# A change to a kernel

A Trainium2 kernel in raw Bass. Each change is traced through the code before it is run; then its result is given, and at the end why.

## The inputs

The reference program's inputs, by name, type and shape:

~~~text
x: float32 [32, 64, 128]
ctx_1024: float32 [32, 64, 128]
fside_Bx16xSxS2_0: float32 [32, 16, 64, 64]
L0_xattn_Wq1: float32 [16, 128, 8]
L0_xattn_Wk1: float32 [16, 128, 8]
L0_xattn_Wv1: float32 [16, 128, 8]
L0_xattn_Wq2: float32 [16, 128, 8]
L0_xattn_Wk2: float32 [16, 128, 8]
L0_xattn_Wv2: float32 [16, 128, 8]
L0_xattn_ln1_g: float32 [128]
L0_xattn_ln1_b: float32 [128]
L0_xattn_ln2_g: float32 [128]
L0_xattn_ln2_b: float32 [128]
L0_xattn_ln3_g: float32 [128]
L0_xattn_ln3_b: float32 [128]
L0_xattn_fc1_w: float32 [128, 128]
L0_xattn_fc1_b: float32 [128]
L0_xattn_fc2_w: float32 [128, 128]
L0_xattn_fc2_b: float32 [128]
L1_xattn_wq: float32 [128, 1024]
L1_xattn_bq: float32 [1024]
L1_xattn_wk: float32 [128, 1024]
L1_xattn_bk: float32 [1024]
L1_xattn_wv: float32 [128, 1024]
L1_xattn_bv: float32 [1024]
L1_xattn_wo: float32 [1024, 128]
L1_xattn_bo: float32 [128]
L1_xattn_ln_g: float32 [128]
L1_xattn_ln_b: float32 [128]
~~~

## The kernel

This version passes the check below.

~~~python
from contextlib import ExitStack
import numpy as np
import concourse.bass as bass
from concourse import mybir
F32 = mybir.dt.float32
BF16 = mybir.dt.bfloat16
F32R = mybir.dt.float32r
ALU = mybir.AluOpType
ACT = mybir.ActivationFunctionType
AX = mybir.AxisListType
P = 128
B, S, D, H = 32, 64, 128, 16
PAIRS = B // 2
DK0 = D // H
DK1 = 64
HD = H * DK1
J = H // 2
HALF = H * S // 2
EPS0, EPS1 = 1e-5, 1e-6
BIG = -1e30
SLOT = 16
CONST = dict(ident=P, blockones=P, hmask=H, vmask=P, row1=1, power=1, eps0=1, eps1=1)
def constants():
    p = np.arange(P)
    c = {
        "ident": np.eye(P),
        "blockones": p[:, None] // S == p[None] // S,
        "hmask": p[:, None] // DK0 == np.arange(H)[None],
        "vmask": p[:, None] // S == (np.arange(P)[None] // DK0) % 2,
        "row1": p[:, None] % S + 1,
        "power": np.full((P, 1), -0.5),
        "eps0": np.full((P, 1), EPS0),
        "eps1": np.full((P, 1), EPS1),
    }
    return np.concatenate([c[k].astype(np.float32) for k in CONST], axis=1)
def bass_two_blocks(nc, consts, columns, x, xT, ctxn, ctxT, fs, Wq1, Wk1, Wv1, Wq2, Wk2, Wv2, fc1T, fc2T,
                    vecs, fc1b, wq, wk, wvT, wo, bq, bk, bv, out):
    with ExitStack() as stack:
        def sb(name, shape, dt=F32):
            return stack.enter_context(nc.sbuf_tensor(name, shape, dt))
        def ps(name):
            return stack.enter_context(nc.psum_tensor(name, [P, HALF], F32))
        def sem(name):
            return stack.enter_context(nc.semaphore(name))
        cst = sb("cst", [P, sum(CONST.values())])
        at, cut = {}, 0
        for k, w in CONST.items():
            at[k] = cst[:, cut:cut + w]
            cut += w
        ident = at["ident"]
        bones = sb("bones", [P, P], BF16)
        bigid = sb("bigid", [P, P], BF16)
        iota_f, iota = sb("iota_f", [P, S * H]), sb("iota", [P, S, H], BF16)
        W = {}
        for n in ("Wq1", "Wk1", "Wv1", "Wq2", "Wk2", "Wv2", "fc1T", "fc2T"):
            W[n] = sb(n + "_sb", [P, P])
        wq_sb, wk_sb = sb("wq_sb", [P, HD]), sb("wk_sb", [P, HD])
        wvT_sb, wo_sb = sb("wvT_sb", [P, J, D]), sb("wo_sb", [P, J, D])
        wvo_hi, wvo_lo = sb("wvo_hi", [P, 2, J, D], F32R), sb("wvo_lo", [P, 2, J, D], F32R)
        VEC = ("ln1_g", "ln1_b", "ln2_g", "ln2_b", "ln3_g", "ln3_b", "ln_g", "ln_b", "bo", "fc2_b")
        vec_sb = sb("vec_sb", [P, len(VEC), D])
        vec = {n: vec_sb[:, k, :] for k, n in enumerate(VEC)}
        fc1b_sb = sb("fc1b_sb", [P, 1])
        bq_sb, bk_sb, bv_sb = (sb(n, [P, J]) for n in ("bq_sb", "bk_sb", "bv_sb"))
        bq8 = sb("bq8", [P, J])
        obias = sb("obias", [P, D])
        w_self, w_columns, w_block0, w_block1, w_fold = (
            sem(n) for n in ("w_self", "w_columns", "w_block0", "w_block1", "w_fold"))
        ready, zeroed = sem("ready"), sem("zeroed")
        bvo_ready, wvo_ready, wvo_high, wvo_split = (
            sem(n) for n in ("bvo_ready", "wvo_ready", "wvo_high", "wvo_split"))
        class Chain:
            pass
        def attention(name):
            a = Chain()
            a.E, a.X = ps(name + "_E"), ps(name + "_X")
            a.qk = sb(name + "_qk", [P, 2, P])
            a.kblk = sb(name + "_kblk", [P, H, P])
            a.q0 = sb(name + "_q0", [P, 2, H])
            a.nz = sb(name + "_nz", [P, H], BF16)
            a.thr = sb(name + "_thr", [P, H], BF16)
            a.lenpos = sb(name + "_lenpos", [P, H])
            a.mask = sb(name + "_mask", [P, S, H], BF16)
            a.mx = sb(name + "_mx", [P, H])
            a.S = sb(name + "_S", [P, H * S])
            a.V = sb(name + "_V", [P, 2, H, SLOT])
            a.PT = sb(name + "_PT", [P, H * S])
            a.zT = sb(name + "_zT", [P, 2, P])
            a.den = sb(name + "_den", [P, H])
            a.rd = sb(name + "_rd", [P, H])
            a.zn = sb(name + "_zn", [P, D])
            a.s_qkv = sem(name + "_qkv")
            a.s_qk = sem(name + "_qk")
            a.s_q0 = sem(name + "_q0")
            a.s_v = sem(name + "_v")
            a.s_kblk = sem(name + "_kblk")
            a.s_e0 = sem(name + "_e0")
            a.s_nz = sem(name + "_nz")
            a.s_cnt = sem(name + "_cnt")
            a.s_thr = sem(name + "_thr")
            a.s_mask = sem(name + "_mask")
            a.s_e = sem(name + "_e")
            a.s_max = sem(name + "_max")
            a.s_sub = sem(name + "_sub")
            a.s_p = sem(name + "_p")
            a.s_pt = sem(name + "_pt")
            a.s_pts = sem(name + "_pts")
            a.s_zt = sem(name + "_zt")
            a.s_zts = sem(name + "_zts")
            a.s_z = sem(name + "_z")
            a.s_zn = sem(name + "_zn")
            return a
        def norm(name, g, b, eps, out_ap):
            l = Chain()
            l.y = sb(name + "_y", [P, D])
            l.st = sb(name + "_st", [P, 6])
            l.mv = sb(name + "_mv", [P, 2])
            l.ve = sb(name + "_ve", [P, 1])
            l.rstd = sb(name + "_rstd", [P, 1])
            l.xh = sb(name + "_xh", [P, D])
            l.xg = sb(name + "_xg", [P, D])
            l.g, l.b, l.eps, l.out = vec[g], vec[b], eps, out_ap
            l.s_y, l.s_st, l.s_rstd, l.s_xh, l.s_xg, l.s_out = (
                sem(name + "_" + s) for s in ("y", "st", "rstd", "xh", "xg", "out"))
            return l
        h1 = sb("h1", [P, D + 1])
        h2 = sb("h2", [P, D])
        x2 = sb("x2", [P, D])
        osb = sb("osb", [P, D])
        A, Bc = attention("A"), attention("B")
        L1 = norm("L1", "ln1_g", "ln1_b", "eps0", h1[:, 0:D])
        L2 = norm("L2", "ln2_g", "ln2_b", "eps0", x2[:])
        L3 = norm("L3", "ln3_g", "ln3_b", "eps0", h2[:])
        L4 = norm("L4", "ln_g", "ln_b", "eps1", osb[:])
        A.xT, A.xn, A.am = sb("A_xT", [P, P]), sb("A_xn", [P, D]), sb("A_am", [P, 1])
        s_xTl, s_xnl, s_m0 = sem("s_xTl"), sem("s_xnl"), sem("s_m0")
        x1r = sb("x1r", [P, D + 1])
        cn, cm, xc = sb("cn", [P, D]), sb("cm", [P, D]), sb("xc", [P, 2, P])
        am1, m1 = sb("am1", [P, 1]), sb("m1", [P, 1])
        x2T, hT, ffn = sb("x2T", [P, P]), sb("hT", [P, P]), sb("ffn", [P, D])
        s_cnl, s_h1c, s_cm, s_xt, s_xts = (sem(n) for n in ("s_cnl", "s_h1c", "s_cm", "s_xt", "s_xts"))
        s_f1, s_f1s, s_f2, s_f2s, s_f3, s_ffn = (sem(n) for n in ("s_f1", "s_f1s", "s_f2", "s_f2s", "s_f3", "s_ffn"))
        C = Chain()
        C.E, C.X = [ps("C_E0"), ps("C_E1")], [ps("C_X0"), ps("C_X1")]
        cT, f = sb("cT", [P, P]), sb("f", [P, H, S])
        kst, Kz = sb("kst", [P, J, P]), sb("Kz", [P, 2, J, P])
        cT_hi, cT_lo = sb("cT_hi", [P, P], F32R), sb("cT_lo", [P, P], F32R)
        vst, VW = sb("vst", [P, 2, J, D]), sb("VW", [P, 2, J, D])
        x3T, x3r, qT = sb("x3T", [P, P]), sb("x3r", [P, D]), sb("qT", [P, J, P])
        Sc, Pc = sb("Sc", [P, H * S]), sb("Pc", [P, H * S])
        mxc, denc, rdc = sb("mxc", [P, H]), sb("denc", [P, H]), sb("rdc", [P, H])
        PTc = sb("PTc", [P, H * S])
        C.s_cTl = sem("C_cTl")
        C.s_fl = sem("C_fl")
        C.s_k = sem("C_k")
        C.s_ks = sem("C_ks")
        C.s_kz = sem("C_kz")
        C.s_v = sem("C_v")
        C.s_vs = sem("C_vs")
        C.s_vz = sem("C_vz")
        C.s_chi = sem("C_chi")
        C.s_clo = sem("C_clo")
        C.s_x3t = sem("C_x3t")
        C.s_x3ts = sem("C_x3ts")
        C.s_x3r = sem("C_x3r")
        C.s_q = sem("C_q")
        C.s_qs = sem("C_qs")
        C.s_e = sem("C_e")
        C.s_s = sem("C_s")
        C.s_max = sem("C_max")
        C.s_sub = sem("C_sub")
        C.s_p = sem("C_p")
        C.s_den = sem("C_den")
        C.s_rd = sem("C_rd")
        C.s_nrm = sem("C_nrm")
        C.s_pt = sem("C_pt")
        C.s_pts = sem("C_pts")
        C.s_o = sem("C_o")
        s_st = sem("s_stored")
        passed, sp_passed = sem("passed"), sem("sp_passed")
        def first_pair(n):
            return isinstance(n, int) and n == 0
        def second_pair(n):
            return isinstance(n, int) and n == 1
        def reused(n):
            return not isinstance(n, int) or n > 0
        def heads(ap):
            return ap.rearrange("p (h t) -> p h t", t=S)
        def run(eng, steps, body_counts):
            first, last = body_counts
            def body(i):
                for chain, step, ahead in ORDER:
                    fn = steps.get(chain + "." + step)
                    n = i + ahead
                    if fn and not (isinstance(n, int) and not 0 <= n < PAIRS):
                        fn(n)
            for i in range(-AHEAD, first):
                body(i)
            with eng.Fori(first, last) as i:
                body(i)
            for i in range(last, PAIRS):
                body(i)
        ENG = (1, PAIRS - AHEAD)
        SPR = (1, PAIRS - AHEAD - 1)
        block = stack.enter_context(nc.Block())
        @block.sync
        def _(sp):
            def pair(ap, n):
                return ap[bass.ds(n * P, P), :]
            def load_x(n):
                if reused(n):
                    sp.wait_ge(A.s_qkv, n)
                sp.dma_start(A.xT[:], xT[:, bass.ds(n * P, P)]).then_inc(s_xTl, 16)
                if reused(n):
                    sp.wait_ge(L1.s_y, n)
                sp.dma_start(A.xn[:], pair(x, n)).then_inc(s_xnl, 16)
            def load_cn(n):
                if reused(n):
                    sp.wait_ge(s_cm, 3 * n)
                sp.dma_start(cn[:], pair(ctxn, n)).then_inc(s_cnl, 16)
            def load_c(n):
                if reused(n):
                    sp.wait_ge(C.s_v, 4 * n)
                    sp.sem_inc(sp_passed, 1)
                sp.dma_start(cT[:], ctxT[:, bass.ds(n * P, P)]).then_inc(C.s_cTl, 16)
            def load_f(n):
                if reused(n):
                    sp.wait_ge(C.s_s, 2 * n)
                sp.dma_start(f[:].rearrange("p h t -> p (h t)"), pair(fs, n)).then_inc(C.s_fl, 16)
            load_x(0)
            for n, ap in (("Wq1", Wq1), ("Wk1", Wk1), ("Wv1", Wv1)):
                sp.dma_start(W[n][:], ap).then_inc(w_self, 16)
            sp.dma_start(cst[:], consts).then_inc(w_self, 16)
            sp.dma_start(iota_f[:], columns.to_broadcast([P, S * H])).then_inc(w_columns, 16)
            for n, ap in (("Wq2", Wq2), ("Wk2", Wk2), ("Wv2", Wv2), ("fc1T", fc1T), ("fc2T", fc2T)):
                sp.dma_start(W[n][:], ap).then_inc(w_block0, 16)
            sp.dma_start(vec_sb[:], vecs.rearrange("(o v) d -> o v d", o=1).to_broadcast([P, len(VEC), D])
                         ).then_inc(w_block0, 16)
            sp.dma_start(fc1b_sb[:], fc1b).then_inc(w_block0, 16)
            load_cn(0)
            for t, ap in ((bq_sb, bq), (bk_sb, bk), (bv_sb, bv)):
                sp.dma_start(t[:], ap).then_inc(w_block0, 16)
            for t, ap in ((wvT_sb, wvT), (wo_sb, wo)):
                sp.dma_start(t[:], ap.rearrange("(j p) d -> p j d", p=P)).then_inc(w_fold, 16)
            for t, ap in ((wk_sb, wk), (wq_sb, wq)):
                sp.dma_start(t[:], ap).then_inc(w_block1, 16)
            load_c(0)
            load_f(0)
            def next_pair(load):
                def step(n):
                    if isinstance(n, int) and n + 1 >= PAIRS:
                        return
                    load(n + 1)
                return step
            def kz(n):
                sp.wait_ge(C.s_ks, 2 * n + 2)
                if reused(n):
                    sp.wait_ge(C.s_e, 2 * n)
                if first_pair(n):
                    sp.wait_ge(zeroed, 1)
                for hl in range(2):
                    r = slice(64 * hl, 64 * hl + 64)
                    sp.dma_start(Kz[r, hl], kst[r]).then_inc(C.s_kz, 16)
            def vz(n):
                if reused(n):
                    sp.wait_ge(C.s_o, 2 * n)
                sp.wait_ge(C.s_vs, 4 * n + 4)
                for hl in range(2):
                    for b in range(2):
                        sp.dma_start(VW[S * hl:S * hl + S, b], vst[S * b:S * b + S, hl]).then_inc(C.s_vz, 16)
            def store(n):
                sp.wait_ge(L4.s_out, n + 1)
                sp.dma_start(pair(out, n), osb[:]).then_inc(s_st, 16)
            run(sp, {"A.loadx": next_pair(load_x), "B.loadc": next_pair(load_cn), "C.loadc": next_pair(load_c),
                     "C.loadf": next_pair(load_f), "C.kz": kz, "C.vz": vz, "C.store": store}, SPR)
            sp.wait_ge(s_st, 16 * PAIRS)
        @block.tensor
        def _(pe):
            mm, tr = nc.tensor.matmul, nc.tensor.transpose
            def fold_weights():
                pe.wait_ge(w_fold, 16 * 2)
                for hl in range(2):
                    r = slice(DK1 * hl, DK1 * hl + DK1)
                    for j in range(J):
                        bank = (C.X, C.E)[hl][j // 4]
                        last = mm(bank[:, (j % 4) * P:(j % 4 + 1) * P], wvT_sb[r, j], wo_sb[r, j], start=True,
                                  stop=True)
                last.then_inc(wvo_ready, 1)
            def qkv(a, wqkv, xq, xkv):
                def step(n):
                    if a is A:
                        pe.wait_ge(s_xTl, 16 * n + 16)
                        if reused(n):
                            pe.wait_ge(A.s_zn, 3 * n)
                    else:
                        pe.wait_ge(s_xts, n + 1)
                        if first_pair(n):
                            pe.wait_ge(w_block0, 16 * 10)
                    mm(a.X[:, 0:P], wqkv[0][:], xq, start=True, stop=True)
                    mm(a.X[:, P:2 * P], wqkv[1][:], xkv, start=True, stop=True)
                    for b in range(2):
                        for r in range(2):
                            last = mm(a.X[S * r:S * r + S, (2 + b) * P:(3 + b) * P], xkv[:, S * b:S * b + S],
                                      wqkv[2][:], start=True, stop=True)
                    last.then_inc(a.s_qkv, 1)
                    if a is A and second_pair(n):
                        fold_weights()
                return step
            def e0(a):
                def step(n):
                    pe.wait_ge(a.s_q0, 2 * n + 2)
                    if reused(n):
                        pe.wait_ge(a.s_zts, n)
                    for b in range(2):
                        last = mm(a.E[S * b:S * b + S, 0:H], a.qk[:, 1, S * b:S * b + S], a.q0[:, b], start=True,
                                  stop=True)
                    last.then_inc(a.s_e0, 1)
                return step
            def cnt(a):
                def step(n):
                    pe.wait_ge(a.s_nz, n + 1)
                    mm(a.E[:, H:2 * H], bones[:], a.nz[:], start=True, stop=True).then_inc(a.s_cnt, 1)
                return step
            def energy(a, hf):
                def step(n):
                    pe.wait_ge(a.s_kblk, 2 * n + 1 + hf)
                    if hf == 0:
                        pe.wait_ge(a.s_thr, 2 * n + 2)
                    else:
                        pe.wait_ge(a.s_sub, 2 * n + 1)
                    for b in range(2):
                        mm(a.E[S * b:S * b + S, :], a.qk[:, 0, S * b:S * b + S],
                           a.kblk[:, 8 * hf:8 * hf + 8, S * b:S * b + S], start=True, stop=False,
                           skip_group_check=True)
                    pe.wait_ge(a.s_mask, n + 1)
                    mm(a.E[:, :], bigid[:], a.mask[:, :, 8 * hf:8 * hf + 8].rearrange("p t h -> p h t"),
                       start=False, stop=True, skip_group_check=True).then_inc(a.s_e, 1)
                return step
            def pt(a, hf):
                def step(n):
                    pe.wait_ge(a.s_p, 2 * n + 1 + hf)
                    if hf == 0:
                        pe.wait_ge(a.s_v, 2 * n + 2)
                    else:
                        pe.wait_ge(a.s_pts, 2 * n + 1)
                    for j in range(4):
                        last = tr(a.X[:, j * P:(j + 1) * P], a.S[:, (4 * hf + j) * P:(4 * hf + j + 1) * P], ident)
                    last.then_inc(a.s_pt, 1)
                return step
            def pv(a, hf):
                def step(n):
                    pe.wait_ge(a.s_pts, 2 * n + 1 + hf)
                    pe.wait_ge(a.s_sub, 2 * n + 2)
                    for j in range(4 * hf, 4 * hf + 4):
                        for b in range(2):
                            q = 32 * (j % 4)
                            c = (j // 4) * P + S * b
                            last = mm(a.E[q:q + 32, c:c + S], a.V[:, b, 2 * j:2 * j + 2].rearrange("p a c -> p (a c)"),
                                      a.PT[:, j * P + S * b:j * P + S * b + S], start=True, stop=True)
                    last.then_inc(a.s_zt, 1)
                return step
            def z(a):
                def step(n):
                    pe.wait_ge(a.s_zts, n + 1)
                    for c in range(2):
                        last = tr(a.X[:, c * P:(c + 1) * P], a.zT[:, c], ident)
                    last.then_inc(a.s_z, 1)
                return step
            def b_tr(n):
                pe.wait_ge(s_cm, 3 * n + 3)
                if reused(n):
                    pe.wait_ge(s_ffn, n)
                tr(Bc.X[:, 0:P], x1r[:, 0:D], ident)
                tr(Bc.X[:, P:2 * P], cm[:], ident).then_inc(s_xt, 1)
            def f1(n):
                pe.wait_ge(L2.s_out, n + 1)
                tr(Bc.X[:, 0:P], x2[:], ident).then_inc(s_f1, 1)
            def f2(n):
                pe.wait_ge(s_f1s, n + 1)
                mm(Bc.E[:, 0:P], W["fc1T"][:], x2T[:], start=True, stop=True).then_inc(s_f2, 1)
            def f3(n):
                pe.wait_ge(s_f2s, n + 1)
                mm(Bc.X[:, 0:P], hT[:], W["fc2T"][:], start=True, stop=True).then_inc(s_f3, 1)
            def c_k(g):
                def step(n):
                    if g == 0:
                        pe.wait_ge(C.s_cTl, 16 * n + 16)
                    if g == 0 and first_pair(n):
                        pe.wait_ge(w_block0, 16 * 10)
                        pe.wait_ge(wvo_split, 4)
                        for j in range(J):
                            last = mm(C.E[0][:, 0:D], bv_sb[:, j:j + 1].to_broadcast([P, P]), wo_sb[:, j],
                                      start=(j == 0), stop=(j == J - 1))
                        last.then_inc(bvo_ready, 1)
                        pe.wait_ge(w_block1, 16 * 2)
                    if reused(n):
                        pe.wait_ge(C.s_vs, 4 * n)
                    for j in range(4):
                        c = (4 * g + j) * P
                        last = mm(C.X[g][:, j * P:(j + 1) * P], wk_sb[:, c:c + P], cT[:], start=True, stop=True)
                    last.then_inc(C.s_k, 1)
                return step
            def c_v(m):
                hl, q = m // 2, m % 2
                def step(n):
                    pe.wait_ge(C.s_clo, n + 1)
                    if hl == 0:
                        pe.wait_ge(C.s_ks, 2 * n + 1 + q)
                    else:
                        pe.wait_ge(C.s_vs, 4 * n + 1 + q)
                    hi, lo = (w[:, hl, 4 * q:4 * q + 4].rearrange("p j d -> p (j d)") for w in (wvo_hi, wvo_lo))
                    mm(C.X[q][:, :], cT_hi[:], hi, start=True, stop=False)
                    mm(C.X[q][:, :], cT_hi[:], lo, start=False, stop=False)
                    mm(C.X[q][:, :], cT_lo[:], hi, start=False, stop=True).then_inc(C.s_v, 1)
                return step
            def c_x3t(n):
                pe.wait_ge(L3.s_out, n + 1)
                if reused(n):
                    pe.wait_ge(L4.s_y, n)
                if first_pair(n):
                    pe.wait_ge(bvo_ready, 2)
                tr(C.E[0][:, 0:P], h2[:], ident).then_inc(C.s_x3t, 1)
            def c_q(g):
                def step(n):
                    pe.wait_ge(C.s_x3ts, n + 1)
                    for j in range(4):
                        c = (4 * g + j) * P
                        last = mm(C.E[g][:, j * P:(j + 1) * P], wq_sb[:, c:c + P], x3T[:], start=True, stop=True)
                    last.then_inc(C.s_q, 1)
                return step
            def c_e(g):
                def step(n):
                    pe.wait_ge(C.s_qs, 2 * n + 1 + g)
                    if g == 0:
                        pe.wait_ge(C.s_kz, 32 * n + 32)
                    for j in range(4):
                        for b in range(2):
                            last = mm(C.E[g][S * b:S * b + S, j * P:(j + 1) * P], qT[:, 4 * g + j, S * b:S * b + S],
                                      Kz[:, :, 4 * g + j, S * b:S * b + S], start=True, stop=True)
                    last.then_inc(C.s_e, 1)
                return step
            def c_pt(g):
                def step(n):
                    pe.wait_ge(C.s_nrm, 2 * n + 1 + g)
                    for j in range(4):
                        c = (4 * g + j) * P
                        last = tr(C.E[g][:, j * P:(j + 1) * P], Pc[:, c:c + P], ident)
                    last.then_inc(C.s_pt, 1)
                return step
            def c_o(g):
                def step(n):
                    pe.wait_ge(C.s_pts, 2 * n + 1 + g)
                    if g == 0:
                        pe.wait_ge(C.s_vz, 64 * n + 64)
                    for j in range(4 * g, 4 * g + 4):
                        for b in range(2):
                            c = j * P + S * b
                            last = mm(C.E[0][S * b:S * b + S, 0:D], PTc[:, c:c + S], VW[:, b, j],
                                      start=(j == 0), stop=(j == J - 1), skip_group_check=True)
                    last.then_inc(C.s_o, 1)
                return step
            steps = {"B.tr": b_tr, "B.f1": f1, "B.f2": f2, "B.f3": f3, "C.x3t": c_x3t,
                     "A.qkv": qkv(A, [W[n] for n in ("Wq1", "Wk1", "Wv1")], A.xT[:], A.xT[:]),
                     "B.qkv": qkv(Bc, [W[n] for n in ("Wq2", "Wk2", "Wv2")], xc[:, 0], xc[:, 1])}
            for g in range(2):
                steps |= {f"C.k_{g}": c_k(g), f"C.v_{g}": c_v(g), f"C.v_{g + 2}": c_v(g + 2),
                          f"C.q_{g}": c_q(g), f"C.e_{g}": c_e(g), f"C.pt_{g}": c_pt(g), f"C.o_{g}": c_o(g)}
            for nm, a in (("A", A), ("B", Bc)):
                steps |= {nm + ".e0": e0(a), nm + ".cnt": cnt(a), nm + ".e_0": energy(a, 0), nm + ".e_1": energy(a, 1),
                          nm + ".pt_0": pt(a, 0), nm + ".pt_1": pt(a, 1),
                          nm + ".pv_0": pv(a, 0), nm + ".pv_1": pv(a, 1), nm + ".z": z(a)}
            pe.wait_ge(w_self, 16 * 4)
            run(pe, steps, ENG)
        @block.scalar
        def _(act):
            def copy_folded():
                act.wait_ge(wvo_ready, 1)
                for hl in range(2):
                    for q in range(2):
                        act.copy(wvo_hi[:, hl, 4 * q:4 * q + 4].rearrange("p j d -> p (j d)"),
                                 (C.X, C.E)[hl][q][:, :]).then_inc(wvo_high, 1)
            def qk(a):
                def step(n):
                    act.wait_ge(a.s_qkv, n + 1)
                    act.copy(a.qk[:].rearrange("p a c -> p (a c)"), a.X[:, 0:2 * P]).then_inc(a.s_qk, 1)
                    if a is A and second_pair(n):
                        copy_folded()
                return step
            def exp(a, hf):
                def step(n):
                    act.wait_ge(a.s_sub, 2 * n + 1 + hf)
                    v = a.S[:, hf * HALF:(hf + 1) * HALF]
                    act.activation(v, v, ACT.Exp, scale=float(DK0) ** -0.5).then_inc(a.s_p, 1)
                return step
            def pts(a, hf):
                def step(n):
                    act.wait_ge(a.s_pt, 2 * n + 1 + hf)
                    act.copy(a.PT[:, hf * HALF:(hf + 1) * HALF], a.X[:, :]).then_inc(a.s_pts, 1)
                return step
            def zts(a):
                def step(n):
                    act.wait_ge(a.s_zt, 2 * n + 2)
                    act.copy(a.zT[:].rearrange("p a c -> p (a c)"), a.E[:, 0:2 * P]).then_inc(a.s_zts, 1)
                return step
            def h1c(n):
                act.wait_ge(L1.s_out, n + 1)
                act.wait_ge(s_m0, 2 * n + 2)
                if reused(n):
                    act.wait_ge(L3.s_y, n)
                act.copy(x1r[:], h1[:]).then_inc(s_h1c, 1)
            def xts(n):
                act.wait_ge(s_xt, n + 1)
                act.copy(xc[:].rearrange("p a c -> p (a c)"), Bc.X[:, 0:2 * P]).then_inc(s_xts, 1)
            def f1s(n):
                act.wait_ge(s_f1, n + 1)
                act.copy(x2T[:], Bc.X[:, 0:P]).then_inc(s_f1s, 1)
            def f2s(n):
                act.wait_ge(s_f2, n + 1)
                if first_pair(n):
                    act.wait_ge(w_block0, 16 * 10)
                act.activation(hT[:], Bc.E[:, 0:P], ACT.Relu, bias=fc1b_sb[:, 0:1]).then_inc(s_f2s, 1)
            def chi(n):
                act.wait_ge(C.s_cTl, 16 * n + 16)
                if reused(n):
                    act.wait_ge(C.s_v, 4 * n)
                act.copy(cT_hi[:], cT[:]).then_inc(C.s_chi, 1)
            def vs(m):
                hl, q = m // 2, m % 2
                def step(n):
                    act.wait_ge(C.s_v, 4 * n + 1 + m)
                    if m == 0 and reused(n):
                        act.wait_ge(C.s_vz, 64 * n)
                    act.copy(vst[:, hl, 4 * q:4 * q + 4].rearrange("p j d -> p (j d)"), C.X[q][:, :]
                             ).then_inc(C.s_vs, 1)
                return step
            def x3ts(n):
                act.wait_ge(C.s_x3t, n + 1)
                act.copy(x3T[:], C.E[0][:, 0:P]).then_inc(C.s_x3ts, 1)
            def qs(g):
                def step(n):
                    act.wait_ge(C.s_q, 2 * n + 1 + g)
                    for j in range(4):
                        last = act.activation(qT[:, 4 * g + j], C.E[g][:, j * P:(j + 1) * P], ACT.Identity,
                                              bias=bq8[:, 4 * g + j:4 * g + j + 1], scale=float(DK1) ** -0.5)
                    last.then_inc(C.s_qs, 1)
                return step
            def c_exp(g):
                def step(n):
                    act.wait_ge(C.s_sub, 2 * n + 1 + g)
                    act.activation(Pc[:, g * HALF:(g + 1) * HALF], Sc[:, g * HALF:(g + 1) * HALF],
                                   ACT.Exp).then_inc(C.s_p, 1)
                return step
            def c_pts(g):
                def step(n):
                    act.wait_ge(C.s_pt, 2 * n + 1 + g)
                    act.copy(PTc[:, g * HALF:(g + 1) * HALF], C.E[g][:, :]).then_inc(C.s_pts, 1)
                return step
            steps = {"B.h1c": h1c, "B.xts": xts, "B.f1s": f1s, "B.f2s": f2s, "C.x3ts": x3ts, "C.chi": chi}
            for nm, a in (("A", A), ("B", Bc)):
                steps |= {nm + ".qk": qk(a), nm + ".exp_0": exp(a, 0), nm + ".exp_1": exp(a, 1),
                          nm + ".pts_0": pts(a, 0), nm + ".pts_1": pts(a, 1), nm + ".zts": zts(a)}
            for g in range(2):
                steps |= {f"C.vs_{g}": vs(g), f"C.vs_{g + 2}": vs(g + 2), f"C.qs_{g}": qs(g),
                          f"C.exp_{g}": c_exp(g), f"C.pts_{g}": c_pts(g)}
            run(act, steps, ENG)
        @block.vector
        def _(dve):
            tt, ts = dve.tensor_tensor, dve.tensor_scalar
            dve.memset(A.V[:], 0.0).then_inc(ready, 1)
            dve.memset(Bc.V[:], 0.0).then_inc(ready, 1)
            dve.wait_ge(w_self, 16 * 4)
            dve.wait_ge(ready, 2)
            for a in (A, Bc):
                dve.tensor_copy(a.V[:, :, :, DK0:DK0 + 1].rearrange("p b (j l) o -> p (b j) (l o)", l=2),
                                at["vmask"].rearrange("p (j l k) -> p j l k", l=2, k=DK0)[:, :, :, 0]
                                [:, 0:1].to_broadcast([P, 2 * J, 2]))
            dve.tensor_copy(bones[:], at["blockones"])
            ts(bigid[:], ident, BIG, None, ALU.mult)
            dve.wait_ge(w_columns, 16)
            dve.tensor_copy(iota[:].rearrange("p t h -> p (t h)"), iota_f[:]).then_inc(ready, 1)
            def split_folded():
                for hl in range(2):
                    for q in range(2):
                        dve.wait_ge(wvo_high, 2 * hl + q + 1)
                        hi, lo = (w[:, hl, 4 * q:4 * q + 4].rearrange("p j d -> p (j d)") for w in (wvo_hi, wvo_lo))
                        tt(lo, (C.X, C.E)[hl][q][:, :], hi, ALU.subtract).then_inc(wvo_split, 1)
            def q0(a):
                def step(n):
                    dve.wait_ge(a.s_qk, n + 1)
                    for b in range(2):
                        ts(a.q0[:, b], at["hmask"], a.qk[:, 0, S * b:S * b + 1], None, ALU.mult).then_inc(a.s_q0, 1)
                    if a is A and second_pair(n):
                        split_folded()
                return step
            def v(a):
                def step(n):
                    dve.wait_ge(a.s_qk, n + 1)
                    for b in range(2):
                        tt(a.V[:, b, :, 0:DK0], a.X[:, (2 + b) * P:(3 + b) * P].rearrange("p (h k) -> p h k", k=DK0),
                           at["vmask"].rearrange("p (h k) -> p h k", k=DK0), ALU.mult).then_inc(a.s_v, 1)
                return step
            def nz(a):
                def step(n):
                    dve.wait_ge(a.s_e0, n + 1)
                    ts(a.nz[:], a.E[:, 0:H], 0.0, None, ALU.not_equal).then_inc(a.s_nz, 1)
                return step
            def thr(a, causal):
                def step(n):
                    dve.wait_ge(a.s_cnt, n + 1)
                    if causal:
                        ts(a.thr[:], a.E[:, H:2 * H], at["row1"], None, ALU.min).then_inc(a.s_thr, 1)
                    else:
                        dve.tensor_copy(a.thr[:], a.E[:, H:2 * H]).then_inc(a.s_thr, 1)
                    ts(a.lenpos[:], a.E[:, H:2 * H], 0.0, None, ALU.is_gt).then_inc(a.s_thr, 1)
                    dve.wait_ge(a.s_thr, 2 * n + 1)
                    if first_pair(n):
                        dve.wait_ge(ready, 3)
                    tt(a.mask[:], iota[:], a.thr[:].unsqueeze(1).to_broadcast([P, S, H]),
                       ALU.is_ge).then_inc(a.s_mask, 1)
                return step
            def maximum(a, hf):
                def step(n):
                    dve.wait_ge(a.s_e, 2 * n + 1 + hf)
                    m = a.mx[:, 8 * hf:8 * hf + 8]
                    dve.tensor_reduce(m, heads(a.E[:, :]), AX.X, ALU.max).then_inc(a.s_max, 1)
                return step
            def sub(a, hf):
                def step(n):
                    m = a.mx[:, 8 * hf:8 * hf + 8]
                    dve.wait_ge(a.s_max, 2 * n + 1 + hf)
                    tt(heads(a.S[:, hf * HALF:(hf + 1) * HALF]), heads(a.E[:, :]),
                       m.unsqueeze(2).to_broadcast([P, 8, S]), ALU.subtract).then_inc(a.s_sub, 1)
                return step
            def zn(a):
                def step(n):
                    dve.wait_ge(a.s_z, n + 1)
                    zv = a.X[:, 0:2 * P].rearrange("p (h c) -> p h c", c=SLOT)
                    tt(a.den[:], zv[:, :, DK0], a.lenpos[:], ALU.mult).then_inc(a.s_zn, 1)
                    dve.wait_ge(a.s_zn, 3 * n + 1)
                    dve.reciprocal(a.rd[:], a.den[:]).then_inc(a.s_zn, 1)
                    dve.wait_ge(a.s_zn, 3 * n + 2)
                    tt(a.zn[:].rearrange("p (h k) -> p h k", k=DK0), zv[:, :, 0:DK0],
                       a.rd[:].unsqueeze(2).to_broadcast([P, H, DK0]), ALU.mult).then_inc(a.s_zn, 1)
                return step
            def y(a, l, m, res):
                def step(n):
                    dve.wait_ge(a.s_zn, 3 * n + 3)
                    dve.scalar_tensor_tensor(l.y[:], a.zn[:], m, res, ALU.mult, ALU.add).then_inc(l.s_y, 1)
                return step
            def stats(l):
                def step(n):
                    dve.wait_ge(l.s_y, n + 1)
                    dve.bn_stats(l.st[:], l.y[:]).then_inc(l.s_st, 1)
                    dve.wait_ge(l.s_st, 2 * n + 1)
                    dve.sem_inc(passed, 1)
                    dve.bn_aggr(l.mv[:], l.st[:]).then_inc(l.s_st, 1)
                return step
            def xh(l):
                def step(n):
                    dve.wait_ge(l.s_rstd, 2 * n + 2)
                    ts(l.xh[:], l.y[:], l.mv[:, 0:1], l.rstd[:, 0:1], ALU.subtract, ALU.mult).then_inc(l.s_xh, 1)
                return step
            def m0(n):
                dve.wait_ge(s_xnl, 16 * n + 16)
                if reused(n):
                    dve.wait_ge(s_h1c, n)
                dve.tensor_reduce(A.am[:], A.xn[:], AX.X, ALU.max, apply_absolute_value=True).then_inc(s_m0, 1)
                dve.wait_ge(s_m0, 2 * n + 1)
                ts(h1[:, D:D + 1], A.am[:], 0.0, None, ALU.is_gt).then_inc(s_m0, 1)
            def b_cm(n):
                dve.wait_ge(s_h1c, n + 1)
                dve.wait_ge(s_cnl, 16 * n + 16)
                dve.tensor_reduce(am1[:], x1r[:, 0:D], AX.X, ALU.max, apply_absolute_value=True).then_inc(s_cm, 1)
                dve.wait_ge(s_cm, 3 * n + 1)
                ts(m1[:], am1[:], 0.0, None, ALU.is_gt).then_inc(s_cm, 1)
                dve.wait_ge(s_cm, 3 * n + 2)
                ts(cm[:], cn[:], m1[:, 0:1], None, ALU.mult).then_inc(s_cm, 1)
            def b_y3(n):
                dve.wait_ge(s_f3, n + 1)
                tt(ffn[:], Bc.X[:, 0:P], vec["fc2_b"], ALU.add).then_inc(s_ffn, 1)
                dve.wait_ge(s_ffn, n + 1)
                dve.scalar_tensor_tensor(L3.y[:], ffn[:], x1r[:, D:D + 1], x2[:], ALU.mult, ALU.add
                                         ).then_inc(L3.s_y, 1)
            def ks(g):
                def step(n):
                    if g == 0 and first_pair(n):
                        dve.wait_ge(w_block0, 16 * 10)
                        ts(bq8[:], bq_sb[:], float(DK1) ** -0.5, None, ALU.mult)
                        dve.wait_ge(bvo_ready, 1)
                        tt(obias[:], C.E[0][:, 0:D], vec["bo"], ALU.add).then_inc(bvo_ready, 1)
                    dve.wait_ge(C.s_k, 2 * n + 1 + g)
                    if reused(n):
                        dve.wait_ge(C.s_kz, 32 * n)
                    tt(kst[:, 4 * g:4 * g + 4], C.X[g][:, :].rearrange("p (j t) -> p j t", t=P),
                       bk_sb[:, 4 * g:4 * g + 4].unsqueeze(2).to_broadcast([P, 4, P]), ALU.add).then_inc(C.s_ks, 1)
                return step
            def fadd(g):
                def step(n):
                    dve.wait_ge(C.s_e, 2 * n + 1 + g)
                    if g == 0:
                        dve.wait_ge(C.s_fl, 16 * n + 16)
                    sc = Sc[:, g * HALF:(g + 1) * HALF]
                    dve.scalar_tensor_tensor(sc, f[:].rearrange("p h t -> p (h t)")[:, g * HALF:(g + 1) * HALF], 2.0,
                                             C.E[g][:, :], ALU.mult, ALU.add).then_inc(C.s_s, 1)
                return step
            def c_max(g):
                def step(n):
                    sc = Sc[:, g * HALF:(g + 1) * HALF]
                    dve.wait_ge(C.s_s, 2 * n + 1 + g)
                    dve.tensor_reduce(mxc[:, 8 * g:8 * g + 8], heads(sc), AX.X, ALU.max).then_inc(C.s_max, 1)
                return step
            def den(g):
                def step(n):
                    dve.wait_ge(C.s_p, 2 * n + 1 + g)
                    d = denc[:, 8 * g:8 * g + 8]
                    dve.tensor_reduce(d, heads(Pc[:, g * HALF:(g + 1) * HALF]), AX.X, ALU.add).then_inc(C.s_den, 1)
                    dve.wait_ge(C.s_den, 2 * n + 1 + g)
                    dve.reciprocal(rdc[:, 8 * g:8 * g + 8], d).then_inc(C.s_rd, 1)
                return step
            def nrm(g):
                def step(n):
                    dve.wait_ge(C.s_rd, 2 * n + 1 + g)
                    pr = heads(Pc[:, g * HALF:(g + 1) * HALF])
                    tt(pr, pr, rdc[:, 8 * g:8 * g + 8].unsqueeze(2).to_broadcast([P, 8, S]),
                       ALU.mult).then_inc(C.s_nrm, 1)
                return step
            def c_y(n):
                dve.wait_ge(C.s_o, 2 * n + 2)
                dve.wait_ge(C.s_x3r, n + 1)
                if reused(n):
                    dve.wait_ge(L4.s_xh, n)
                tt(L4.y[:], C.E[0][:, 0:D], x3r[:], ALU.add).then_inc(L4.s_y, 1)
            steps = {"A.m0": m0, "B.cm": b_cm, "B.y3": b_y3, "C.y": c_y,
                     "A.thr": thr(A, True), "B.thr": thr(Bc, False),
                     "A.y": y(A, L1, h1[:, D:D + 1], A.xn[:]), "B.y": y(Bc, L2, m1[:, 0:1], x1r[:, 0:D])}
            for k, l in (("A.", L1), ("B.", L2), ("B.3", L3), ("C.", L4)):
                steps |= {k + "st": stats(l), k + "xh": xh(l)}
            for nm, a in (("A", A), ("B", Bc)):
                steps |= {nm + ".q0": q0(a), nm + ".vz": v(a), nm + ".nz": nz(a), nm + ".zn": zn(a),
                          nm + ".max_0": maximum(a, 0), nm + ".max_1": maximum(a, 1),
                          nm + ".sub_0": sub(a, 0), nm + ".sub_1": sub(a, 1)}
            for g in range(2):
                steps |= {f"C.ks_{g}": ks(g), f"C.fadd_{g}": fadd(g), f"C.max_{g}": c_max(g), f"C.den_{g}": den(g),
                          f"C.nrm_{g}": nrm(g)}
            run(dve, steps, ENG)
        @block.gpsimd
        def _(pool):
            tt, ts = pool.tensor_tensor, pool.tensor_scalar
            pool.memset(Kz[:], 0.0).then_inc(zeroed, 1)
            def kblk(a, hf):
                def step(n):
                    pool.wait_ge(a.s_qk, n + 1)
                    tt(a.kblk[:, 8 * hf:8 * hf + 8], a.qk[:, 1].unsqueeze(1).to_broadcast([P, 8, P]),
                       at["hmask"][:, 8 * hf:8 * hf + 8].unsqueeze(2).to_broadcast([P, 8, P]),
                       ALU.mult).then_inc(a.s_kblk, 1)
                return step
            def rstd(l):
                def step(n):
                    pool.wait_ge(l.s_st, 2 * n + 2)
                    tt(l.ve[:], l.mv[:, 1:2], at[l.eps], ALU.add).then_inc(l.s_rstd, 1)
                    pool.wait_ge(l.s_rstd, 2 * n + 1)
                    tt(l.rstd[:], l.ve[:], at["power"], ALU.pow).then_inc(l.s_rstd, 1)
                return step
            def gb(l, *free):
                def step(n):
                    if first_pair(n):
                        pool.wait_ge(w_block0, 16 * 10)
                    pool.wait_ge(l.s_xh, n + 1)
                    tt(l.xg[:], l.xh[:], l.g, ALU.mult).then_inc(l.s_xg, 1)
                    pool.wait_ge(l.s_xg, n + 1)
                    if reused(n):
                        for readers, per in free:
                            pool.wait_ge(readers, per * n)
                    tt(l.out, l.xg[:], l.b, ALU.add).then_inc(l.s_out, 1)
                return step
            def x3c(n):
                pool.wait_ge(L3.s_out, n + 1)
                if reused(n):
                    pool.wait_ge(L4.s_y, n)
                if first_pair(n):
                    pool.wait_ge(bvo_ready, 2)
                tt(x3r[:], h2[:], obias[:], ALU.add).then_inc(C.s_x3r, 1)
            def clo(n):
                pool.wait_ge(C.s_chi, n + 1)
                tt(cT_lo[:], cT[:], cT_hi[:], ALU.subtract).then_inc(C.s_clo, 1)
            def c_sub(g):
                def step(n):
                    pool.wait_ge(C.s_max, 2 * n + 1 + g)
                    v = heads(Sc[:, g * HALF:(g + 1) * HALF])
                    tt(v, v, mxc[:, 8 * g:8 * g + 8].unsqueeze(2).to_broadcast([P, 8, S]),
                       ALU.subtract).then_inc(C.s_sub, 1)
                return step
            steps = {"C.x3c": x3c, "C.clo": clo, "C.sub_0": c_sub(0), "C.sub_1": c_sub(1),
                     "A.kblk_0": kblk(A, 0), "A.kblk_1": kblk(A, 1), "B.kblk_0": kblk(Bc, 0), "B.kblk_1": kblk(Bc, 1),
                     "A.gb": gb(L1, (s_h1c, 1)),
                     "B.gb": gb(L2, (L3.s_y, 1)),
                     "B.3gb": gb(L3, (C.s_x3r, 1), (C.s_x3t, 1)),
                     "C.gb": gb(L4, (s_st, 16))}
            for k, l in (("A.", L1), ("B.", L2), ("B.3", L3), ("C.", L4)):
                steps[k + "rstd"] = rstd(l)
            pool.wait_ge(w_self, 16 * 4)
            run(pool, steps, ENG)
TURN = """
A.m0+2 B.h1c+1 C.vs_3+0 B.3xh+0 C.vz+0 B.cm+1 A.qkv+2 B.3gb+0 B.loadc+1 A.qk+2 C.x3c+0 C.x3t+0 B.tr+1 A.q0+2
C.x3ts+0 B.xts+1 C.q_0+0 B.qkv+1 A.vz+2 B.qk+1 A.e0+2 B.q0+1 C.qs_0+0 C.q_1+0 A.kblk_0+2 B.vz+1 A.nz+2
B.e0+1 C.qs_1+0 B.kblk_0+1 A.kblk_1+2 C.e_0+0 B.nz+1 A.cnt+2 B.kblk_1+1 C.fadd_0+0 A.thr+2 C.e_1+0 B.cnt+1
C.max_0+0 A.e_0+2 B.thr+1 B.e_0+1 C.sub_0+0 A.max_0+2 C.fadd_1+0 B.max_0+1 C.max_1+0 A.sub_0+2 B.sub_0+1
C.exp_0+0 A.e_1+2 C.sub_1+0 B.e_1+1 A.exp_0+2 B.exp_0+1 C.den_0+0 B.max_1+1 A.max_1+2 C.nrm_0+0 C.exp_1+0
B.pt_0+1 A.pt_0+2 B.sub_1+1 C.den_1+0 C.loadc+0 C.loadf+0 C.pt_0+0 A.sub_1+2 B.exp_1+1 C.nrm_1+0 C.pts_0+0
B.pts_0+1 A.exp_1+2 B.pt_1+1 A.pts_0+2 C.pt_1+0 B.pts_1+1 C.o_0+0 A.pt_1+2 C.pts_1+0 B.pv_0+1 A.pts_1+2
C.chi+1 B.pv_1+1 C.clo+1 B.zts+1 A.pv_0+2 C.k_0+1 C.o_1+0 B.z+1 A.pv_1+2 B.zn+1 C.k_1+1 C.ks_0+1 A.zts+2
B.y+1 C.v_0+1 C.y+0 A.z+2 B.st+1 C.ks_1+1 C.kz+1 C.v_1+1 B.rstd+1 A.zn+2 C.st+0 B.xh+1 A.y+2 C.rstd+0
C.vs_0+1 B.gb+1 A.loadx+2 B.f1+1 C.xh+0 C.vs_1+1 A.st+2 B.f1s+1 C.v_2+1 B.f2+1 C.gb+0 A.rstd+2 B.f2s+1
C.store+0 C.v_3+1 A.xh+2 B.f3+1 A.gb+2 B.y3+1 C.vs_2+1 B.3st+1 B.3rstd+1
"""
ORDER = [(w[0], w[2:].split("+")[0], int(w.split("+")[1])) for w in TURN.split()]
AHEAD = max(k for _, _, k in ORDER)
_OUT = ((B, S, D), "float32")
def kernel(**inputs):
    import concourse.bacc as _bacc
    from concourse.bass_utils import run_bass_kernel_spmd as _run
    g = {k: np.asarray(v) for k, v in inputs.items()}
    L0 = {k[9:]: v for k, v in g.items() if k.startswith("L0_xattn_")}
    L1 = {k[9:]: v for k, v in g.items() if k.startswith("L1_xattn_")}
    T = B * S
    x, c, fs = g["x"], g["ctx_1024"], g["fside_Bx16xSxS2_0"]
    def col(v):
        return v.reshape(J, P).T
    arrays = {
        "consts": constants(),
        "columns": np.repeat(np.arange(S), H)[None].astype(np.float32),
        "x": x.reshape(T, D), "xT": x.reshape(T, D).T, "ctxn": c.reshape(T, D), "ctxT": c.reshape(T, D).T,
        "fs": fs.transpose(0, 2, 1, 3).reshape(T, H * S),
        **{n: L0[n].transpose(1, 0, 2).reshape(D, D) for n in ("Wq1", "Wk1", "Wv1", "Wq2", "Wk2", "Wv2")},
        "fc1T": L0["fc1_w"].T, "fc2T": L0["fc2_w"].T,
        "vecs": np.stack([L0["ln1_g"], L0["ln1_b"], L0["ln2_g"], L0["ln2_b"], L0["ln3_g"], L0["ln3_b"], L1["ln_g"],
                          L1["ln_b"], L1["bo"], L0["fc2_b"]]),
        "fc1b": L0["fc1_b"].reshape(D, 1),
        "wq": L1["wq"], "wk": L1["wk"], "wvT": L1["wv"].T, "wo": L1["wo"],
        "bq": col(L1["bq"]), "bk": col(L1["bk"]), "bv": col(L1["bv"]),
    }
    nc = _bacc.Bacc("TRN2", target_bir_lowering=False, num_devices=1)
    named, args = {}, []
    for name, a in arrays.items():
        a = np.ascontiguousarray(a)
        named[f"in_{name}"] = a
        args.append(nc.dram_tensor(f"in_{name}", a.shape, mybir.dt.from_np(a.dtype), kind="ExternalInput").ap())
    args.append(nc.dram_tensor("out_0", (T, D), F32, kind="ExternalOutput").ap())
    bass_two_blocks(nc, *args)
    r = _run(nc, [named], core_ids=[0])
    return r.results[0]["out_0"].reshape(_OUT[0])
~~~

## The check

Each version is built for the chip and then run in the instruction-level simulator with its race detector on. The run must end, and the outputs must be finite and agree with the reference within bounds. A version can fail by a data race, a semaphore race, a deadlock, NaN or inf, wrong values, a read of memory that it has not written, or a refusal by the build. The simulator fills memory that was never written with NaN and refuses most reads of bytes that still belong to an earlier tile. The race detector takes semaphore waits and drains, with what follows from them, as order. Queue order serves between TensorE's matmuls and transposes, except in the row-tile case below; on another engine it does not order a compute instruction's write after an earlier compute instruction's read, whatever the distance. It also counts as data races, when nothing orders them, two engines on one PSUM bank and 32-partition quadrant, reads included; two matmuls from different row tiles of one tiling mode into one bank and quadrant; and two Pool instructions in which different Q7 cores both read or both write the same 16 partitions, the cores being counted from each operand's start partition. A wait on an engine's compute instruction covers its earlier compute instructions. Most reads of SBUF or PSUM bytes last written under another tensor's name are refused, padding included.

## Change 1, to the kernel above

~~~diff
--- before.py
+++ after.py
@@ -180,8 +180,6 @@
         passed, sp_passed = sem("passed"), sem("sp_passed")
         def first_pair(n):
             return isinstance(n, int) and n == 0
-        def second_pair(n):
-            return isinstance(n, int) and n == 1
         def reused(n):
             return not isinstance(n, int) or n > 0
         def heads(ap):
@@ -232,6 +230,8 @@
                 sp.dma_start(W[n][:], ap).then_inc(w_self, 16)
             sp.dma_start(cst[:], consts).then_inc(w_self, 16)
             sp.dma_start(iota_f[:], columns.to_broadcast([P, S * H])).then_inc(w_columns, 16)
+            for t, ap in ((wvT_sb, wvT), (wo_sb, wo)):
+                sp.dma_start(t[:], ap.rearrange("(j p) d -> p j d", p=P)).then_inc(w_fold, 16)
             for n, ap in (("Wq2", Wq2), ("Wk2", Wk2), ("Wv2", Wv2), ("fc1T", fc1T), ("fc2T", fc2T)):
                 sp.dma_start(W[n][:], ap).then_inc(w_block0, 16)
             sp.dma_start(vec_sb[:], vecs.rearrange("(o v) d -> o v d", o=1).to_broadcast([P, len(VEC), D])
@@ -240,8 +240,6 @@
             load_cn(0)
             for t, ap in ((bq_sb, bq), (bk_sb, bk), (bv_sb, bv)):
                 sp.dma_start(t[:], ap).then_inc(w_block0, 16)
-            for t, ap in ((wvT_sb, wvT), (wo_sb, wo)):
-                sp.dma_start(t[:], ap.rearrange("(j p) d -> p j d", p=P)).then_inc(w_fold, 16)
             for t, ap in ((wk_sb, wk), (wq_sb, wq)):
                 sp.dma_start(t[:], ap).then_inc(w_block1, 16)
             load_c(0)
@@ -277,14 +275,14 @@
         @block.tensor
         def _(pe):
             mm, tr = nc.tensor.matmul, nc.tensor.transpose
-            def fold_weights():
-                pe.wait_ge(w_fold, 16 * 2)
-                for hl in range(2):
-                    r = slice(DK1 * hl, DK1 * hl + DK1)
-                    for j in range(J):
-                        bank = (C.X, C.E)[hl][j // 4]
-                        last = mm(bank[:, (j % 4) * P:(j % 4 + 1) * P], wvT_sb[r, j], wo_sb[r, j], start=True,
-                                  stop=True)
+            def fold_weights(part):
+                if part == 0:
+                    pe.wait_ge(w_fold, 16 * 2)
+                hl, q = part // 2, part % 2
+                r = slice(DK1 * hl, DK1 * hl + DK1)
+                for j in range(4):
+                    last = mm((C.X, C.E)[hl][q][:, j * P:(j + 1) * P], wvT_sb[r, 4 * q + j], wo_sb[r, 4 * q + j],
+                              start=True, stop=True)
                 last.then_inc(wvo_ready, 1)
             def qkv(a, wqkv, xq, xkv):
                 def step(n):
@@ -303,8 +301,6 @@
                             last = mm(a.X[S * r:S * r + S, (2 + b) * P:(3 + b) * P], xkv[:, S * b:S * b + S],
                                       wqkv[2][:], start=True, stop=True)
                     last.then_inc(a.s_qkv, 1)
-                    if a is A and second_pair(n):
-                        fold_weights()
                 return step
             def e0(a):
                 def step(n):
@@ -335,6 +331,8 @@
                     pe.wait_ge(a.s_mask, n + 1)
                     mm(a.E[:, :], bigid[:], a.mask[:, :, 8 * hf:8 * hf + 8].rearrange("p t h -> p h t"),
                        start=False, stop=True, skip_group_check=True).then_inc(a.s_e, 1)
+                    if a is A and first_pair(n):
+                        fold_weights(hf)
                 return step
             def pt(a, hf):
                 def step(n):
@@ -346,6 +344,8 @@
                     for j in range(4):
                         last = tr(a.X[:, j * P:(j + 1) * P], a.S[:, (4 * hf + j) * P:(4 * hf + j + 1) * P], ident)
                     last.then_inc(a.s_pt, 1)
+                    if a is A and first_pair(n):
+                        fold_weights(2 + hf)
                 return step
             def pv(a, hf):
                 def step(n):
@@ -473,29 +473,30 @@
             run(pe, steps, ENG)
         @block.scalar
         def _(act):
-            def copy_folded():
-                act.wait_ge(wvo_ready, 1)
-                for hl in range(2):
-                    for q in range(2):
-                        act.copy(wvo_hi[:, hl, 4 * q:4 * q + 4].rearrange("p j d -> p (j d)"),
-                                 (C.X, C.E)[hl][q][:, :]).then_inc(wvo_high, 1)
+            def copy_folded(part):
+                act.wait_ge(wvo_ready, part + 1)
+                hl, q = part // 2, part % 2
+                act.copy(wvo_hi[:, hl, 4 * q:4 * q + 4].rearrange("p j d -> p (j d)"),
+                         (C.X, C.E)[hl][q][:, :]).then_inc(wvo_high, 1)
             def qk(a):
                 def step(n):
                     act.wait_ge(a.s_qkv, n + 1)
                     act.copy(a.qk[:].rearrange("p a c -> p (a c)"), a.X[:, 0:2 * P]).then_inc(a.s_qk, 1)
-                    if a is A and second_pair(n):
-                        copy_folded()
                 return step
             def exp(a, hf):
                 def step(n):
                     act.wait_ge(a.s_sub, 2 * n + 1 + hf)
                     v = a.S[:, hf * HALF:(hf + 1) * HALF]
                     act.activation(v, v, ACT.Exp, scale=float(DK0) ** -0.5).then_inc(a.s_p, 1)
+                    if a is A and first_pair(n):
+                        copy_folded(hf)
                 return step
             def pts(a, hf):
                 def step(n):
                     act.wait_ge(a.s_pt, 2 * n + 1 + hf)
                     act.copy(a.PT[:, hf * HALF:(hf + 1) * HALF], a.X[:, :]).then_inc(a.s_pts, 1)
+                    if a is A and first_pair(n):
+                        copy_folded(2 + hf)
                 return step
             def zts(a):
                 def step(n):
@@ -589,8 +590,6 @@
                     dve.wait_ge(a.s_qk, n + 1)
                     for b in range(2):
                         ts(a.q0[:, b], at["hmask"], a.qk[:, 0, S * b:S * b + 1], None, ALU.mult).then_inc(a.s_q0, 1)
-                    if a is A and second_pair(n):
-                        split_folded()
                 return step
             def v(a):
                 def step(n):
@@ -659,6 +658,8 @@
                 def step(n):
                     dve.wait_ge(l.s_rstd, 2 * n + 2)
                     ts(l.xh[:], l.y[:], l.mv[:, 0:1], l.rstd[:, 0:1], ALU.subtract, ALU.mult).then_inc(l.s_xh, 1)
+                    if l is L1 and first_pair(n):
+                        split_folded()
                 return step
             def m0(n):
                 dve.wait_ge(s_xnl, 16 * n + 16)
~~~

### Trace

1. The diff, in its order.
 - `second_pair` is deleted.
 - sync: the two `w_fold` DMAs (wvT_sb, wo_sb) move ahead of the `w_block0` loads.
 - tensor: `fold_weights(part)` does four matmuls into one bank. It is called after `A.e_0`, `A.e_1` (parts 0, 1: C.X[0], C.X[1]) and after `A.pt_0`, `A.pt_1` (parts 2, 3: C.E[0], C.E[1]) at pair 0. The call after qkv goes. `wvo_ready` now reaches 4 instead of 1.
 - scalar: `copy_folded(part)` copies one bank to a quarter of wvo_hi, after `A.exp_0/1` and `A.pts_0/1`. The call after qk goes.
 - vector: `split_folded()` moves from A.q0 of pair 1 to L1's xh of pair 0.

2. Names and trips. `second_pair` had three users (qkv, qk, q0), and all three lose their calls. `AHEAD` is 2 and `ENG` is (1, 14), so bodies -2, -1, 0 are unrolled. Chain A has n = i + 2, so pair 0 of A is body -2, with integer n. Inside `Fori` n is not an int and `first_pair` is false, so each call is emitted once. `l is L1` picks only A's norm; `L1` there is the local chain, not the dict in `kernel`.

3. The DMAs. Does the move alter any count? `w_fold` gets 2 × 16 = 32, and PE waits `16 * 2` in part 0, the full count. Parts 1 to 3 are later on PE. `w_block0` still totals 5 + 1 + 1 + 3 = 10 DMAs, as `16 * 10` asks. `wo_sb` is also read by the bvo matmuls in `c_k(0)`, later on the PE queue than the `w_fold` wait. The moved DMAs have no wait before them, so nothing can hold them back. Closed.

4. Coverage of the fold. Old: hl 0..1, j 0..7, bank `(C.X, C.E)[hl][j // 4]`. New: part 0 is hl 0, q 0, j 0..3; part 1 is hl 0, q 1, global j 4..7; parts 2 and 3 are the same for hl 1. Columns are `j * P`, 4 × 128 fp32 = 2 KiB, one bank. The operands are `wvT_sb[r, 4 * q + j]`, matching. Scalar writes `wvo_hi[:, hl, 4 * q:4 * q + 4]` from the same bank. Values are the same.

5. Deadlock in body -2. In TURN, A's order is e_0, max_0, sub_0, e_1, exp_0, max_1, pt_0, sub_1, exp_1, pts_0, pt_1, pts_1, pv, zts, z, zn, y, st, rstd, xh. B and C have n < 0 and emit nothing.
 - PE: e_0, fold 0, e_1 (`s_sub` 1, from DVE), fold 1, pt_0 (`s_p` 1), fold 2, pt_1 (`s_p` 2, `s_pts` 1), fold 3.
 - ACT: exp_0, copy 0 (`wvo_ready` 1), exp_1, copy 1 (2), pts_0, copy 2 (3), pts_1, copy 3 (4).
 Can copy 0 block what PE needs? `s_p` 1 is incremented by exp_0 before copy 0, and fold 0 waits on DMA only. Copy 1 needs fold 1, which is behind e_1; e_1 needs `s_sub` 1, `s_mask` 1 and `s_kblk` 2, none behind ACT's copies. exp_1 needs sub_1, from e_1. Copy 2 needs fold 2, behind pt_0, satisfied by exp_0. pt_1 needs `s_pts` 1, which pts_0 increments ahead of copy 2. Copy 3 needs fold 3, directly after pt_1. No cycle.

6. DVE. `split_folded` waits `wvo_high` 1 to 4 after xh(0). xh(0) already depends on `s_z`, which depends on zts(0), which follows copy 3 in ACT's program. So these waits have producers already issued and no path back from DVE. `s_xh` is incremented before the split, so Pool's `gb` is not held.

7. Is `wvo_ready` a semaphore race, as parts 0 and 1 use row tile 0:64 and parts 2 and 3 use 64:128? If completions could swap, a wait for 2 might be met by parts 0 and 2. Between fold 1 and fold 2 stand pt_0's transposes over all 128 rows, and the Trainium skill, on the tensor engine, states that MATMULs start and complete in program order. All four increments come from PE in that order. Value 2 means fold 1 done. Closed.

8. Row tiles into one bank and quadrant: parts 0 and 1 write C.X from rows 0:64, parts 2 and 3 write C.E from rows 64:128. No bank receives both. Neighbours (e_1, pt_0, pt_1) use 128 contraction rows and write A.E or A.X. The eight psum tensors of 2 KiB occupy the eight banks one each, so A and C do not share one.

9. Bank conflicts across engines. While ACT reads C.X[0] in copy 0, PE may run fold 1 into C.X[1] or fold 2 into C.E[0]: other banks. DVE reads bank k only after `wvo_high` k + 1, so ACT's read of it has ended. `start=True` per matmul clears bits over the bank, but no accumulation is open there; the energy group in A.E has closed with `stop=True` before the call.

10. Next writers of those banks: `c_k(0)` for n = 0 is in body -1. It has `pe.wait_ge(wvo_split, 4)` before the bvo matmuls into C.E[0] and before C.X[0]. Value 4 follows the last DVE subtraction, which itself waited on all four ACT copies, so reads by both engines are ordered ahead of PE. C.X[1] and C.E[1] are written later on PE (`C.k_1`, `C.q_1`). `c_v` reads wvo_hi and wvo_lo after the same wait.

11. Lost orderings. The old calls also made DVE at A.q0(1) wait on ACT, ACT wait on PE, and PE at C.k_0 wait on a later DVE point. Did pair 1 lean on that? Check A. V written by v(1): `s_qk` 2 comes after PE's qkv(1), later on PE than pv(0), the reader. thr(1) over the mask's read of thr(0): `s_cnt` 2 comes after PE's earlier wait `s_mask` 1. A.qk overwritten by qk(1): `s_qkv` 2 comes from qkv(1), which waited `s_zn` 3, after DVE's q0(0); Pool's kblk reads were waited by PE's `s_kblk`. First-use constants: bq8 and obias are written in C.ks_0, after the old and new split alike; obias has `bvo_ready` 2, bq8 is ahead of L3's xh(0), from which x3t gets `L3.s_out`. Later pairs have the same steps with no fold waits at all. Nothing found.

12. Operand legality: the shapes and engines of the matmuls, copies and subtraction are as before; only their places move. No buffer grows.

13. Weighing: no fault was found. The riskiest access is the PE's reuse of C.X[0] and C.E[0] in `c_k(0)` against ACT and DVE reads of the folded product, closed by `pe.wait_ge(wvo_split, 4)`. The forecast is a pass, with a small remainder for a missed transitive order in the prologue.

Verdict before the run: it passes the check (chance of passing: 94 in 100).

### Result

The version passed the check.

## Why change 1 passed

A near version deadlocked:

~~~text
DeadlockException: Deadlock detected!
simulate(): machine quiescent with 54 timeline(s) still parked — deadlock:
  core 0 I-1264: parked on SemWait { wait: SyncWait { sync_type: semaphore, id: 127, ant_name: Some("A_zt"), wait_mode: sem_ge_imm, wait_value: Some(4), wait_reg: None }, receive_overhead_ns: 8 }
  core 0 I-1642: parked on SemWait { wait: SyncWait { sync_type: semaphore, id: 149, ant_name: Some("B_z"), wait_mode: sem_ge_imm, wait_value: Some(1), wait_reg: None }, receive_overhead_ns: 7 }
[cut]
~~~

From that version to this one (the hunks that bear on the fault; 7 others are left out):

~~~diff
--- before.py
+++ after.py
@@ -645,6 +641,4 @@
                     tt(a.zn[:].rearrange("p (h k) -> p h k", k=DK0), zv[:, :, 0:DK0],
                        a.rd[:].unsqueeze(2).to_broadcast([P, H, DK0]), ALU.mult).then_inc(a.s_zn, 1)
-                    if a is A and second_pair(n):
-                        split_folded()
                 return step
             def y(a, l, m, res):
@@ -665,4 +659,6 @@
                     dve.wait_ge(l.s_rstd, 2 * n + 2)
                     ts(l.xh[:], l.y[:], l.mv[:, 0:1], l.rstd[:, 0:1], ALU.subtract, ALU.mult).then_inc(l.s_xh, 1)
+                    if l is L1 and first_pair(n):
+                        split_folded()
                 return step
             def m0(n):
~~~

The easiest place to break is the wait `pe.wait_ge(wvo_split, 4)` in `c_k`, met at `C.k_0` of pair 0, in body -1. PE runs its queue in order, so all four increments of `wvo_split` must be reachable without any PE work behind that wait. This follows from the code.

Here `if l is L1 and first_pair(n):` puts `split_folded()` after `A.xh` of pair 0, in body -2. Everything it needs from the bodies (among it the four fold parts and `A.z` on PE, the four copies on ACT and `A.rstd` on Pool) stands in body -2, with no PE step behind that wait, so value 4 arrives.

The near version called `split_folded()` at the end of `zn` for A, pair 1, in body -1. TURN places `C.k_0` before `B.z`, `A.pv_1` and `A.z`. DVE had to pass `B.zn` and `A.zn` before splitting, and both need PE steps behind `C.k_0`.

The message fits. `A_zt` waiting for 4 is ACT's `zts` at pair 1 (2n + 2), short of `A.pv_1`. `B_z` waiting for 1 is DVE's `zn` for B at pair 0, short of `B.z`. PE's own parked wait is in the cut part; it is likely the one on `wvo_split`.

On a chip. No chip run of this version is shown, and a pass in the simulator leaves that open.

The trace in hindsight. The forecast was right. Steps 5 and 6 decided it: ACT's four copies precede `zts(0)`, and the split after `xh(0)` has "no path back from DVE". Step 10 adds that `C.k_0` of pair 0 is one body later, though it uses the wait only as order, not as a deadlock risk. Recounted: `w_fold` 32, `w_block0` 10 DMAs, `wvo_ready` 4, `s_zn` 3 before `qkv(1)`, and eight PSUM tensors for eight banks all agree with the code. The pass settles, for the check, the remainder left in step 13 for a missed order in the prologue. No step rested on unseen lines.

To carry over. When one-time work is moved within a software-pipelined order, expand the turn into bodies and check that each step producing a waited count depends on nothing that stands behind that wait on the waiting engine's queue.
